# A change to a kernel

A Trainium2 kernel in raw Bass. Each change is traced through the code before it is run; then its result is given, and at the end why.

## The inputs

From the reference program:

~~~python
kernel_name = 'mk_cond_resid_d2_seqx_r4_4a8c89'
_drawn_inputs = setup_inputs
def setup_inputs(seed: int=0):
    np.random.seed(seed)
    _w = jnp.asarray
    def _rec_inputs():
        import jax
        import jax.numpy as jnp
        _rk = jax.random.key(seed)
        x = -7.109e-05 + 0.9999 * jax.random.normal(jax.random.fold_in(_rk, 1), (128, 64, 512), jnp.float32)
        _lenS = 64 - jax.random.randint(jax.random.fold_in(_rk, 7), (128,), 0, max(1, 64 // 4) + 1, jnp.int32)
        _lenS2 = 64 - jax.random.randint(jax.random.fold_in(_rk, 8), (128,), 0, max(1, 64 // 4) + 1, jnp.int32)
        itok_B_0_7 = jax.random.randint(jax.random.fold_in(_rk, 11), (128,), 0, 8, jnp.int32)
        itok_B_1_198 = jax.random.randint(jax.random.fold_in(_rk, 12), (128,), 1, 199, jnp.int32)
        return (x, itok_B_0_7, itok_B_1_198)
    x, itok_B_0_7, itok_B_1_198 = _rec_inputs()
    def _L0_cond_setup():
        import jax, jax.numpy as jnp
        import numpy as np
        B, C, D, T, N_SUBJECTS = (128, 64, 64, 512, 8)
        key = jax.random.key(seed)
        kx, ks, kw = jax.random.split(key, 3)
        x = jax.random.normal(kx, (B, C, T), dtype=jnp.float32)
        subjects = jax.random.randint(ks, (B,), 0, N_SUBJECTS, dtype=jnp.int64)
        weights = jax.random.normal(kw, (N_SUBJECTS, C, D), dtype=jnp.float32) * (1.0 / C ** 0.5)
        return {'x': x, 'subjects': subjects, 'weights': weights}
    _L0_cond_all = _L0_cond_setup()
    _L0_cond_in = {k: v for k, v in _L0_cond_all.items() if k in ('weights',)}
    del _L0_cond_all
    def _L1_cond_setup():
        import jax, jax.numpy as jnp
        import numpy as np
        B, C, T = (128, 64, 512)
        S, D = (200, 64)
        key = jax.random.key(seed)
        k1, k2, k3 = jax.random.split(key, 3)
        x = jax.random.normal(k1, (B, C, T), dtype=jnp.float32)
        conditions = jax.random.randint(k2, (B,), 0, S, dtype=jnp.int64)
        weights = jax.random.normal(k3, (S, C, D), dtype=jnp.float32) / jnp.sqrt(jnp.float32(C))
        return {'x': x, 'conditions': conditions, 'weights': weights}
    _L1_cond_all = _L1_cond_setup()
    _L1_cond_in = {k: v for k, v in _L1_cond_all.items() if k in ('weights',)}
    del _L1_cond_all
    return {'x': x, 'itok_B_0_7': itok_B_0_7, 'itok_B_1_198': itok_B_1_198, 'L0_cond_weights': _L0_cond_in['weights'], 'L1_cond_weights': _L1_cond_in['weights']}
def setup_inputs(seed=0):
    import zlib
    import numpy as np
    out = dict(_drawn_inputs(seed))
    spreads = {}
    factors = {}
    for name, (base, spread) in spreads.items():
        noise = np.random.default_rng([zlib.crc32(name.encode()), seed]).standard_normal(out[name].shape)
        drawn = base * np.exp(spread * noise) if base else spread * noise
        out[name] = jnp.asarray(drawn.astype(out[name].dtype))
    for name, factor in factors.items():
        out[name] = (out[name] * factor).astype(out[name].dtype)
    return out
~~~

## The kernel

This version passes the check below.

~~~python
import concourse.bass as bass
from concourse import mybir
from contextlib import ExitStack
def kernel_body(
    nc: bass.Bass,
    x_dram: bass.AP,
    subject_dram: bass.AP,
    cond_dram: bass.AP,
    w0_dram: bass.AP,
    w1_dram: bass.AP,
    out_dram: bass.AP,
):
    fp32 = mybir.dt.float32
    i32 = mybir.dt.int32
    ALU = mybir.AluOpType
    B, C, T = x_dram.shape
    S0 = w0_dram.shape[0]
    P = 2 * C
    J = 2
    Q = C // J
    SLOT = 4
    SLOTS = B // SLOT
    UNIT = 2 * SLOT
    UNITS = B // UNIT
    BANK = 512
    assert B == P and T == BANK and UNIT * C == BANK
    ROWS = S0 * C // P
    BLOCKS = [(0, 1), (1, 1), (2, 2), (4, 2), (6, 2), (8, 4), (12, 4)]
    M_COLUMNS = 4
    M_RING = 8
    M_BANK = 6
    Y_RING = 3
    TURN = 8
    TURNS = C // TURN
    W1_RING = 4
    EARLY = 2
    POOL = mybir.EngineType.Pool
    DVE = mybir.EngineType.DVE
    HALVES = [slice(0, C), slice(C, P)]
    QUARTERS = [slice(r * Q, (r + 1) * Q) for r in range(SLOT)]
    x_view = x_dram.rearrange("(s b) (p j) t -> (b p) s (j t)", b=SLOT, j=J)
    out_view = out_dram.rearrange("(s b) (q i) t -> (b q) s (i t)", b=SLOT, i=J)
    ctx = ExitStack()
    with ctx:
        def sb(name, shape, dt):
            return ctx.enter_context(nc.sbuf_tensor(name, shape, dt))
        def sem(name):
            return ctx.enter_context(nc.semaphore(name))
        xy = sb("xy", [P, SLOTS, J * T], fp32)
        w0_rows = sb("w0_rows", [P, ROWS, C], fp32)
        w0t = sb("w0t", [P, S0 * C], fp32)
        w1_rows = sb("w1_rows", [B, C, C], fp32)
        w1 = sb("w1", [P, UNITS * SLOT, C], fp32)
        w0b = sb("w0b", [P, UNITS * SLOT, C], fp32)
        m_diag = sb("m_diag", [P, 2, M_RING, J, P], fp32)
        ident = sb("ident", [P, P], fp32)
        cond = sb("cond", [B, 1], i32)
        subjects = sb("subjects", [1, B], i32)
        psum = ctx.enter_context(nc.psum_tensor("psum", [P, 8, BANK], fp32))
        w0_psum = psum[0:C, 7, :]
        s_cond = sem("s_cond")
        s_subjects = sem("s_subjects")
        s_w0_rows = sem("s_w0_rows")
        s_gather = sem("s_gather")
        s_gather_sent = sem("s_gather_sent")
        s_m_clear = sem("s_m_clear")
        s_zeros = sem("s_zeros")
        s_ident = sem("s_ident")
        s_w0_turned = sem("s_w0_turned")
        s_w0t = sem("s_w0t")
        s_w1_plus = sem("s_w1_plus")
        s_w1_turned = sem("s_w1_turned")
        s_w1_v = sem("s_w1_v")
        s_w1_s = sem("s_w1_s")
        s_w0b = sem("s_w0b")
        s_w0b_early = sem("s_w0b_early")
        s_m_psum = sem("s_m_psum")
        s_m_v = sem("s_m_v")
        s_m_s = sem("s_m_s")
        s_y_psum = sem("s_y_psum")
        s_y_v = sem("s_y_v")
        s_y_s = sem("s_y_s")
        s_x = [sem(f"s_x{n}") for n in range(UNITS)]
        s_out = [sem(f"s_out{n}") for n in range(UNITS)]
        block = ctx.enter_context(nc.Block())
        @block.sync
        def _(sp):
            def load(s, n):
                sp.dma_start(xy[:, s:s + n, :], x_view[:, s:s + n, :]).then_inc(s_x[s // 2], 16)
            sp.dma_start(cond[:, :], cond_dram.rearrange("(b o) -> b o", o=1)).then_inc(s_cond, 16)
            load(0, 2)
            load(2, 1)
            sp.wait_ge(s_gather_sent, 1)
            load(3, 1)
            for v in range(2, UNITS):
                load(2 * v, 2)
            for v in range(UNITS):
                sp.wait_ge(s_y_v, 4 * (v + 1))
                sp.wait_ge(s_y_s, 4 * (v + 1))
                sp.dma_start(out_view[:, 2 * v:2 * v + 2, :], xy[:, 2 * v:2 * v + 2, :]).then_inc(s_out[v], 16)
            for v in range(UNITS):
                sp.wait_ge(s_out[v], 16)
        @block.gpsimd
        def _(pool):
            nc.gpsimd.memset(ident[:, :], 0.0).then_inc(s_zeros, 1)
            pool.wait_ge(s_zeros, 1)
            nc.gpsimd.affine_select(out=ident[:, :], in_=ident[:, :], compare_op=ALU.not_equal, fill=1.0,
                                    base=0, pattern=[[-1, P]], channel_multiplier=1).then_inc(s_ident, 1)
            pool.wait_ge(s_cond, 16)
            nc.gpsimd.indirect_dma_start(
                out=w1_rows[:, :, :].rearrange("b d e -> b (d e)"), out_offset=None,
                in_=w1_dram.rearrange("s d e -> s (d e)"),
                in_offset=bass.IndirectOffsetOnAxis(ap=cond[:, 0:1], axis=0),
                engine_sem=s_gather_sent).then_inc(s_gather, 16)
            pool.wait_ge(s_subjects, 16)
            for first in range(EARLY * UNIT, B, 2 * UNIT):
                _, picked = nc.values_load_multi_w_load_instructions(
                    subjects[0:1, first:first + 2 * UNIT], engines=(POOL,), min_val=0, max_val=S0 - 1,
                    skip_runtime_bounds_check_because="subjects index the 8 matrices")
                if first == EARLY * UNIT:
                    pool.wait_ge(s_gather, 16)
                    pool.wait_ge(s_w0t, 4)
                for n in range(2 * UNIT):
                    v, odd, r = (first + n) // UNIT, n // SLOT % 2, n % SLOT
                    nc.gpsimd.tensor_copy(w0b[HALVES[odd], v * SLOT + r, :],
                                          w0t[HALVES[odd], bass.ds(picked[n] * C, C)]).then_inc(s_w0b, 1)
        @block.tensor
        def _(pe):
            pe.wait_ge(s_ident, 1)
            pe.wait_ge(s_w0_rows, 16)
            for z in range(ROWS):
                last = nc.tensor.transpose(w0_psum[:, z * P:(z + 1) * P], w0_rows[:, z, :], ident[:, :])
            last.then_inc(s_w0_turned, 1)
            of = ident[:, :].rearrange("q (v o r) -> q o v r", o=2, r=SLOT)
            pe.wait_ge(s_w1_plus, 1)
            for n in range(TURNS):
                if n >= W1_RING:
                    before = n - W1_RING
                    pe.wait_ge((s_w1_v, s_w1_s)[before % 2], before // 2 + 1)
                for z in range(TURN):
                    for odd, rows in enumerate(HALVES):
                        last = nc.tensor.matmul(psum[rows, n % W1_RING, z * C:(z + 1) * C],
                                                w1_rows[:, :, n * TURN + z], of[:, odd, :, :],
                                                start=True, stop=True)
                last.then_inc(s_w1_turned, 1)
            def products(k):
                first, n = BLOCKS[k]
                if first + n <= EARLY:
                    pe.wait_ge(s_w0b_early, UNIT * (first + n))
                else:
                    pe.wait_ge(s_w0b, UNIT * (first + n - EARLY))
                if k >= 1:
                    pe.wait_ge(s_m_v, SLOT * k)
                    pe.wait_ge(s_m_s, SLOT * k)
                for v in range(first, first + n):
                    for j in range(J):
                        for r in range(SLOT):
                            for odd, rows in enumerate(HALVES):
                                at = (v % M_COLUMNS * J + j) * C
                                last = nc.tensor.matmul(psum[QUARTERS[r], M_BANK + odd, at:at + C],
                                                        w0b[rows, v * SLOT + r, j * Q:(j + 1) * Q],
                                                        w1[rows, v * SLOT + r, :], start=True, stop=True)
                last.then_inc(s_m_psum, 1)
            def apply(k):
                first, n = BLOCKS[k]
                pe.wait_ge(s_m_v, SLOT * (k + 1))
                pe.wait_ge(s_m_s, SLOT * (k + 1))
                for s in range(2 * first, 2 * (first + n)):
                    v, odd = s // 2, s % 2
                    pe.wait_ge(s_x[v], 32 if v == 1 else 16)
                    if s >= Y_RING:
                        pe.wait_ge(s_y_v, 2 * (s - Y_RING + 1))
                        pe.wait_ge(s_y_s, 2 * (s - Y_RING + 1))
                    for j in range(J):
                        for h, rows in enumerate(HALVES):
                            last = nc.tensor.matmul(psum[:, 2 * (s % Y_RING) + h, :],
                                                    m_diag[rows, odd, v % M_RING, j, :],
                                                    xy[rows, s, j * T:(j + 1) * T],
                                                    start=j == 0, stop=j == J - 1)
                    last.then_inc(s_y_psum, 1)
            pe.wait_ge(s_w1_v, TURNS // 2)
            pe.wait_ge(s_w1_s, TURNS // 2)
            products(0)
            for k in range(len(BLOCKS)):
                if k + 1 < len(BLOCKS):
                    products(k + 1)
                apply(k)
        def copy_w1(eng, copy, done, n):
            eng.wait_ge(s_w1_turned, n + 1)
            part = slice(n * TURN // J, (n + 1) * TURN // J)
            copy(w1[:, :, :].rearrange("q p (i e) -> q p i e", i=J)[:, :, :, part],
                 psum[:, n % W1_RING, :].rearrange("q (y i p) -> q p i y", i=J, p=UNITS * SLOT)).then_inc(done, 1)
        def copy_m(eng, copy, done, odd, k):
            first, n = BLOCKS[k]
            eng.wait_ge(s_m_psum, k + 1)
            if first + n > M_RING:
                eng.wait_ge(s_y_psum, 2 * (first + n - M_RING))
            at = first % M_COLUMNS * J * C
            for r, rows in enumerate(QUARTERS):
                to = m_diag[rows, odd, first % M_RING:first % M_RING + n, :, :].rearrange(
                    "q v j (i b e) -> q b (v j) i e", i=J, b=2)
                copy(to[:, r % 2, :, :, :],
                     psum[rows, M_BANK + odd, at:at + n * J * C].rearrange("q (w i e) -> q w i e", i=J, e=Q)
                     ).then_inc(done, 1)
        def copy_y(eng, copy, done, i, s):
            eng.wait_ge(s_y_psum, s + 1)
            for h, rows in enumerate(HALVES):
                copy(xy[rows, s, i * T:(i + 1) * T], psum[HALVES[i], 2 * (s % Y_RING) + h, :]).then_inc(done, 1)
        def copies(eng, copy, w1_done, m_done, y_done, odd):
            for n in range(odd, TURNS, 2):
                copy_w1(eng, copy, w1_done, n)
            eng.wait_ge(s_m_clear, 1)
            copy_m(eng, copy, m_done, odd, 0)
            copy_m(eng, copy, m_done, odd, 1)
            for k, (first, n) in enumerate(BLOCKS):
                for s in range(2 * first, 2 * (first + n)):
                    copy_y(eng, copy, y_done, odd, s)
                if k + 2 < len(BLOCKS):
                    copy_m(eng, copy, m_done, odd, k + 2)
        @block.vector
        def _(dve):
            dve.wait_ge(s_gather_sent, 1)
            nc.vector.memset(m_diag[:, :, :, :, :], 0.0).then_inc(s_m_clear, 1)
            dve.wait_ge(s_ident, 1)
            dve.wait_ge(s_subjects, 16)
            dve.wait_ge(s_w0_turned, 1)
            turned = w0_psum.rearrange("q (y j s k) -> q j s k y", y=J, j=J, s=S0)
            one = ident[0:C, 0:C].rearrange("q (o k y j) -> q j o k y", o=1, y=J, j=J)
            for rows in HALVES:
                for j in range(J):
                    nc.vector.tensor_tensor(
                        w0t[rows, :].rearrange("q (s j k y) -> q j s k y", s=S0, j=J, y=J)[:, j, :, :, :],
                        turned[:, j, :, :, :],
                        one[:, j, :, :, :].to_broadcast((C, S0, Q // J, J)), ALU.add).then_inc(s_w0t, 1)
            _, picked = nc.values_load_multi_w_load_instructions(
                subjects[0:1, 0:EARLY * UNIT], engines=(DVE,), min_val=0, max_val=S0 - 1,
                skip_runtime_bounds_check_because="subjects index the 8 matrices")
            dve.wait_ge(s_w0t, 4)
            for n in range(EARLY * UNIT):
                v, odd, r = n // UNIT, n // SLOT % 2, n % SLOT
                nc.vector.tensor_copy(w0b[HALVES[odd], v * SLOT + r, :],
                                      w0t[HALVES[odd], bass.ds(picked[n] * C, C)]).then_inc(s_w0b_early, 1)
            dve.wait_ge(s_gather, 16)
            diagonal = w1_rows[:, :, :].rearrange("b d e -> b (d e)")[:, ::C + 1]
            nc.vector.tensor_scalar_add(diagonal, diagonal, 1.0).then_inc(s_w1_plus, 1)
            copies(dve, nc.vector.tensor_copy, s_w1_v, s_m_v, s_y_v, 0)
        @block.scalar
        def _(act):
            act.dma_start(w0_rows[:, :, :], w0_dram.rearrange("s (k j) d -> (s k) j d", j=ROWS)
                          ).then_inc(s_w0_rows, 16)
            act.dma_start(subjects[:, :], subject_dram.rearrange("(o b) -> o b", o=1)).then_inc(s_subjects, 16)
            copies(act, nc.scalar.copy, s_w1_s, s_m_s, s_y_s, 1)
_INS = ['x', 'itok_B_0_7', 'itok_B_1_198', 'L0_cond_weights', 'L1_cond_weights']
_OUTS = [((128, 64, 512), 'float32')]
def kernel(**inputs):
    import numpy as _np
    import concourse.bacc as _bacc
    from concourse import mybir as _mybir
    from concourse.bass_utils import run_bass_kernel_spmd as _run
    nc = _bacc.Bacc("TRN2", target_bir_lowering=False, num_devices=1)
    arrays, args = {}, []
    for name in _INS:
        a = _np.ascontiguousarray(inputs[name])
        arrays[f"in_{name}_dram"] = a
        args.append(nc.dram_tensor(f"in_{name}_dram", a.shape, _mybir.dt.from_np(a.dtype), kind="ExternalInput").ap())
    for i, (shape, dtype) in enumerate(_OUTS):
        dt = _mybir.dt.from_np(_np.dtype(dtype))
        args.append(nc.dram_tensor(f"out_{i}_dram", shape, dt, kind="ExternalOutput").ap())
    kernel_body(nc, *args)
    r = _run(nc, [arrays], core_ids=[0])
    got = tuple(r.results[0][f"out_{i}_dram"] for i in range(len(_OUTS)))
    return got[0]
~~~

## The check

Each version is built for the chip and then run in the instruction-level simulator with its race detector on. The run must end, and the outputs must be finite and agree with the reference within bounds. A version can fail by a data race, a semaphore race, a deadlock, NaN or inf, wrong values, a read of memory that it has not written, or a refusal by the build. The simulator fills memory that was never written with NaN and refuses most reads of bytes that still belong to an earlier tile. The race detector takes semaphore waits and drains, with what follows from them, as order. Queue order serves between TensorE's matmuls and transposes, except in the row-tile case below; on another engine it does not order a compute instruction's write after an earlier compute instruction's read, whatever the distance. It also counts as data races, when nothing orders them, two engines on one PSUM bank and 32-partition quadrant, reads included; two matmuls from different row tiles of one tiling mode into one bank and quadrant; and two Pool instructions in which different Q7 cores both read or both write the same 16 partitions, the cores being counted from each operand's start partition. A wait on an engine's compute instruction covers its earlier compute instructions. Most reads of SBUF or PSUM bytes last written under another tensor's name are refused, padding included.

## Change 1, to the kernel above

~~~diff
--- before.py
+++ after.py
@@ -32,7 +32,7 @@
     Y_RING = 3
     TURN = 8
     TURNS = C // TURN
-    W1_RING = 4
+    W1_RING = 3
     EARLY = 2
     POOL = mybir.EngineType.Pool
     DVE = mybir.EngineType.DVE
@@ -54,6 +54,7 @@
         w0b = sb("w0b", [P, UNITS * SLOT, C], fp32)
         m_diag = sb("m_diag", [P, 2, M_RING, J, P], fp32)
         ident = sb("ident", [P, P], fp32)
+        mask = sb("mask", [P, 2], fp32)
         cond = sb("cond", [B, 1], i32)
         subjects = sb("subjects", [1, B], i32)
         psum = ctx.enter_context(nc.psum_tensor("psum", [P, 8, BANK], fp32))
@@ -63,7 +64,7 @@
         s_w0_rows = sem("s_w0_rows")
         s_gather = sem("s_gather")
         s_gather_sent = sem("s_gather_sent")
-        s_m_clear = sem("s_m_clear")
+        s_mask = sem("s_mask")
         s_zeros = sem("s_zeros")
         s_ident = sem("s_ident")
         s_w0_turned = sem("s_w0_turned")
@@ -106,6 +107,11 @@
             pool.wait_ge(s_zeros, 1)
             nc.gpsimd.affine_select(out=ident[:, :], in_=ident[:, :], compare_op=ALU.not_equal, fill=1.0,
                                     base=0, pattern=[[-1, P]], channel_multiplier=1).then_inc(s_ident, 1)
+            nc.gpsimd.memset(mask[:, :], 0.0).then_inc(s_zeros, 1)
+            pool.wait_ge(s_zeros, 2)
+            for r, rows in enumerate(QUARTERS):
+                nc.gpsimd.memset(mask[rows, r % 2:r % 2 + 1], 1.0).then_inc(s_mask, 1)
+            pool.wait_ge(s_mask, SLOT)
             pool.wait_ge(s_cond, 16)
             nc.gpsimd.indirect_dma_start(
                 out=w1_rows[:, :, :].rearrange("b d e -> b (d e)"), out_offset=None,
@@ -131,17 +137,15 @@
             for z in range(ROWS):
                 last = nc.tensor.transpose(w0_psum[:, z * P:(z + 1) * P], w0_rows[:, z, :], ident[:, :])
             last.then_inc(s_w0_turned, 1)
-            of = ident[:, :].rearrange("q (v o r) -> q o v r", o=2, r=SLOT)
             pe.wait_ge(s_w1_plus, 1)
             for n in range(TURNS):
                 if n >= W1_RING:
-                    before = n - W1_RING
-                    pe.wait_ge((s_w1_v, s_w1_s)[before % 2], before // 2 + 1)
+                    pe.wait_ge(s_w1_v, J * (n - W1_RING + 1))
+                    pe.wait_ge(s_w1_s, J * (n - W1_RING + 1))
                 for z in range(TURN):
-                    for odd, rows in enumerate(HALVES):
-                        last = nc.tensor.matmul(psum[rows, n % W1_RING, z * C:(z + 1) * C],
-                                                w1_rows[:, :, n * TURN + z], of[:, odd, :, :],
-                                                start=True, stop=True)
+                    bank = 2 * (n % W1_RING) + z // 4
+                    last = nc.tensor.transpose(psum[0:C, bank, (z % 4) * B:(z % 4 + 1) * B],
+                                               w1_rows[:, :, n * TURN + z], ident[:, :])
                 last.then_inc(s_w1_turned, 1)
             def products(k):
                 first, n = BLOCKS[k]
@@ -150,8 +154,8 @@
                 else:
                     pe.wait_ge(s_w0b, UNIT * (first + n - EARLY))
                 if k >= 1:
-                    pe.wait_ge(s_m_v, SLOT * k)
-                    pe.wait_ge(s_m_s, SLOT * k)
+                    pe.wait_ge(s_m_v, 2 * k)
+                    pe.wait_ge(s_m_s, 2 * k)
                 for v in range(first, first + n):
                     for j in range(J):
                         for r in range(SLOT):
@@ -163,8 +167,8 @@
                 last.then_inc(s_m_psum, 1)
             def apply(k):
                 first, n = BLOCKS[k]
-                pe.wait_ge(s_m_v, SLOT * (k + 1))
-                pe.wait_ge(s_m_s, SLOT * (k + 1))
+                pe.wait_ge(s_m_v, 2 * (k + 1))
+                pe.wait_ge(s_m_s, 2 * (k + 1))
                 for s in range(2 * first, 2 * (first + n)):
                     v, odd = s // 2, s % 2
                     pe.wait_ge(s_x[v], 32 if v == 1 else 16)
@@ -178,49 +182,50 @@
                                                     xy[rows, s, j * T:(j + 1) * T],
                                                     start=j == 0, stop=j == J - 1)
                     last.then_inc(s_y_psum, 1)
-            pe.wait_ge(s_w1_v, TURNS // 2)
-            pe.wait_ge(s_w1_s, TURNS // 2)
+            pe.wait_ge(s_w1_v, J * TURNS)
+            pe.wait_ge(s_w1_s, J * TURNS)
             products(0)
             for k in range(len(BLOCKS)):
                 if k + 1 < len(BLOCKS):
                     products(k + 1)
                 apply(k)
-        def copy_w1(eng, copy, done, n):
+        def copy_w1(eng, copy, done, odd, n):
             eng.wait_ge(s_w1_turned, n + 1)
+            bank = 2 * (n % W1_RING)
             part = slice(n * TURN // J, (n + 1) * TURN // J)
-            copy(w1[:, :, :].rearrange("q p (i e) -> q p i e", i=J)[:, :, :, part],
-                 psum[:, n % W1_RING, :].rearrange("q (y i p) -> q p i y", i=J, p=UNITS * SLOT)).then_inc(done, 1)
-        def copy_m(eng, copy, done, odd, k):
+            turned = psum[0:C, bank:bank + 2, :].rearrange("q y (z i v o r) -> q o i v r (y z)", z=2, i=J, o=2, r=SLOT)
+            to = w1[HALVES[odd], :, :].rearrange("q (v r) (i e) -> q i v r e", r=SLOT, i=J)
+            for i in range(J):
+                copy(to[:, i, :, :, part], turned[:, odd, i, :, :, :]).then_inc(done, 1)
+        def copy_m(eng, scale, done, odd, k):
             first, n = BLOCKS[k]
             eng.wait_ge(s_m_psum, k + 1)
             if first + n > M_RING:
                 eng.wait_ge(s_y_psum, 2 * (first + n - M_RING))
             at = first % M_COLUMNS * J * C
-            for r, rows in enumerate(QUARTERS):
-                to = m_diag[rows, odd, first % M_RING:first % M_RING + n, :, :].rearrange(
-                    "q v j (i b e) -> q b (v j) i e", i=J, b=2)
-                copy(to[:, r % 2, :, :, :],
-                     psum[rows, M_BANK + odd, at:at + n * J * C].rearrange("q (w i e) -> q w i e", i=J, e=Q)
-                     ).then_inc(done, 1)
+            to = m_diag[:, odd, first % M_RING:first % M_RING + n, :, :].rearrange(
+                "q v j (i b e) -> q b (v j) i e", i=J, b=2)
+            for b in range(2):
+                scale(to[:, b, :, :, :],
+                      psum[:, M_BANK + odd, at:at + n * J * C].rearrange("q (w i e) -> q w i e", i=J, e=Q),
+                      mask[:, b:b + 1]).then_inc(done, 1)
         def copy_y(eng, copy, done, i, s):
             eng.wait_ge(s_y_psum, s + 1)
             for h, rows in enumerate(HALVES):
                 copy(xy[rows, s, i * T:(i + 1) * T], psum[HALVES[i], 2 * (s % Y_RING) + h, :]).then_inc(done, 1)
-        def copies(eng, copy, w1_done, m_done, y_done, odd):
-            for n in range(odd, TURNS, 2):
-                copy_w1(eng, copy, w1_done, n)
-            eng.wait_ge(s_m_clear, 1)
-            copy_m(eng, copy, m_done, odd, 0)
-            copy_m(eng, copy, m_done, odd, 1)
+        def copies(eng, copy, scale, w1_done, m_done, y_done, odd):
+            for n in range(TURNS):
+                copy_w1(eng, copy, w1_done, odd, n)
+            eng.wait_ge(s_mask, SLOT)
+            copy_m(eng, scale, m_done, odd, 0)
+            copy_m(eng, scale, m_done, odd, 1)
             for k, (first, n) in enumerate(BLOCKS):
                 for s in range(2 * first, 2 * (first + n)):
                     copy_y(eng, copy, y_done, odd, s)
                 if k + 2 < len(BLOCKS):
-                    copy_m(eng, copy, m_done, odd, k + 2)
+                    copy_m(eng, scale, m_done, odd, k + 2)
         @block.vector
         def _(dve):
-            dve.wait_ge(s_gather_sent, 1)
-            nc.vector.memset(m_diag[:, :, :, :, :], 0.0).then_inc(s_m_clear, 1)
             dve.wait_ge(s_ident, 1)
             dve.wait_ge(s_subjects, 16)
             dve.wait_ge(s_w0_turned, 1)
@@ -243,13 +248,13 @@
             dve.wait_ge(s_gather, 16)
             diagonal = w1_rows[:, :, :].rearrange("b d e -> b (d e)")[:, ::C + 1]
             nc.vector.tensor_scalar_add(diagonal, diagonal, 1.0).then_inc(s_w1_plus, 1)
-            copies(dve, nc.vector.tensor_copy, s_w1_v, s_m_v, s_y_v, 0)
+            copies(dve, nc.vector.tensor_copy, nc.vector.tensor_scalar_mul, s_w1_v, s_m_v, s_y_v, 0)
         @block.scalar
         def _(act):
             act.dma_start(w0_rows[:, :, :], w0_dram.rearrange("s (k j) d -> (s k) j d", j=ROWS)
                           ).then_inc(s_w0_rows, 16)
             act.dma_start(subjects[:, :], subject_dram.rearrange("(o b) -> o b", o=1)).then_inc(s_subjects, 16)
-            copies(act, nc.scalar.copy, s_w1_s, s_m_s, s_y_s, 1)
+            copies(act, nc.scalar.copy, nc.scalar.mul, s_w1_s, s_m_s, s_y_s, 1)
 _INS = ['x', 'itok_B_0_7', 'itok_B_1_198', 'L0_cond_weights', 'L1_cond_weights']
 _OUTS = [((128, 64, 512), 'float32')]
 def kernel(**inputs):
~~~

### Trace

1. Hunks in diff order.
- `W1_RING` goes from 4 to 3.
- New SBUF tensor `mask` of [128, 2] fp32.
- Semaphore `s_m_clear` is replaced by `s_mask`.
- Pool adds two stages of memset on `mask`, using `s_zeros` and `s_mask`.
- The PE W1 loop drops `of` and the two-half matmuls. It uses transposes into `psum[0:C, 2*(n%3)+z//4, ...]`, with new ring waits.
- The waits in `products` and `apply` change from `SLOT * k` to `2 * k`. The final W1 waits become `J * TURNS`.
- `copy_w1` gains `odd`, reads two banks and issues two copies.
- `copy_m` becomes two scaled writes over all 128 partitions.
- `copies` runs every n on both engines.
- The DVE memset of `m_diag` and its `s_gather_sent` wait go away.
- The call sites pass `tensor_scalar_mul` and `nc.scalar.mul`.

2. Ring and banks. With `W1_RING = 3`, n%3 gives bank pairs 0-1, 2-3 and 4-5. `w0_psum` is in bank 7 and the M products use banks 6 and 7, so the W1 turns never touch them. Each bank holds four transposes of B=128 fp32 columns, 4*128 = 512, which is one full bank. Each output stays inside its bank.

3. SBUF space. `mask` adds 8 bytes per partition. The large tensors are 128 KiB for `xy`, 16 KiB each for `w1_rows`, `w1`, `w0b` and `m_diag`, and about 4 KiB for the rest. That makes about 196 KiB against 208 usable, so the growth does not matter.

4. Mask on Pool. The zero memset increments `s_zeros` to 2, and `pool.wait_ge(s_zeros, 2)` stands before the ones. The earlier wait for 1 was passed before the second increment was issued, and no other engine waits on `s_zeros`. The ones memsets for r = 1, 2 and 3 start at partitions 32, 64 and 96, where the Q7 cores counted from the start partition differ from those of the full memset. The wait orders those pairs. The four ones memsets cover disjoint partitions. `s_mask` reaches 4, and both consumers wait for `SLOT` = 4. Rows r=0 and r=2 get the one in column 0, rows r=1 and r=3 in column 1, which matches the old `r % 2`.

5. Transposes. The input `w1_rows[:, :, e]` is 128 partitions by 64 elements of d at step 64. The output is 64 partitions by 128 batch columns, and `ident` is 128 by 128. The shapes agree with `psum[0:C, bank, ...]`. `s_ident` was waited for at the top of the PE block, and `s_w1_plus` gates the source. All of them use the same row tile from partition 0.

6. Is the index arithmetic of `copy_w1` right? Bank column = (z i v o r) with 2*2*16*2*4 = 512. Local z = 4y + 2z' + i, so the source column is 8n + 4y + 2z' + i. This is 2*(4n + 2y + z') + i. The destination slot is i with e = 4n + (2y + z'), and `part` is 4n to 4n+4. For n=0 it is 0:4 and for n=7 it is 28:32. The batch is 8v + 4o + r, with `odd` choosing o and the destination half. The merge (y z) has strides 512 and 256 with z=2, which fuses. The values are those the old code produced. Three free dims remain on each side, and the partition move 0-63 to 64-127 starts on a legal boundary.

7. Which engines now read the W1 banks, and when? The loop in `copies` is `for n in range(TURNS): copy_w1(eng, copy, w1_done, odd, n)` on both DVE and ACT. Each does `eng.wait_ge(s_w1_turned, n + 1)` and reads `psum[0:C, bank:bank + 2, :]`, with `odd` choosing only columns.
- n=0: DVE reads banks 0 and 1, partitions 0-63, columns with o=0. ACT reads banks 0 and 1, partitions 0-63, columns with o=1.
- n=4: n%3 = 1, and both read banks 2 and 3, partitions 0-63.
- n=7: n%3 = 1, banks 2 and 3 again, by both.
Before the change n was even on DVE and odd on ACT, so the two always held different banks.

8. Does anything order the pair? DVE's copy increments `s_w1_v` and ACT's increments `s_w1_s`. Only PE waits on these. Neither DVE nor ACT waits on the other's semaphore. Both are released by the same `s_w1_turned` value. For n=0 no ring wait intervenes either. The Trainium skill's PSUM page says that ScalarE and VectorE reads on one bank and quadrant collide, disjoint columns included, with an error and mostly wrong data. The check counts such reads as a data race. Quadrants 0 and 1 of banks 0 and 1 are thus touched by two unordered engines. Nothing closes this suspicion.

9. PE ring reuse. At n=3 PE waits for `J * 1` = 2 on both semaphores, which are the two copies of n=0 by each engine. At n=7 it waits for 10, meaning n=0..4 are finished, and n=4 used the same pair of banks. The final wait of 16 covers all 8 turns at 2 copies each. No deadlock arises, since each copy of n depends only on transpose n.

10. `copy_m`. Each call increments twice, so block k is finished at 2(k+1), which matches `2 * (k + 1)` in `apply` and `2 * k` in `products(k)`. DVE reads bank 6 and ACT bank 7, which are different banks. All four quarters of those columns are written by `products(k)` before `s_m_psum`, so full-partition reads find written data. Block 5 (first 8, n 4) has at = 0 and width 512, and lands in ring entries 0-3 after the `s_y_psum` wait of 8. The off-diagonal parts are finite values times 0, which replace the removed memset, and the two b writes cover all 128 columns of each entry. `m_diag` is therefore wholly written before it is read, and the removed `s_m_clear` has no remaining waiter.

11. Operands. `tensor_scalar_mul` with `mask[:, b:b + 1]` is a [P, 1] pointer scalar in SBUF with one PSUM tensor input, which is allowed. `nc.scalar.mul` with the same operand amounts to the per-partition scale that the ScalarE page describes. Whether the helper itself accepts an access pattern is not printed. `copy_y` is unchanged: the engines read different halves of one bank. The first writes to banks 0-3 by `apply(0)` follow the waits for 16.

12. Removal of the DVE `s_gather_sent` wait. It fed only the memset, and `s_gather` is still waited for before the diagonal add. `w1_rows` stays ordered.

13. Weighing. Waits, indices and zero masking all hold. The one fault is in step 8: from n=0 on, DVE and ACT read the same two banks and the same quadrants with no order between them. It needs no unusual schedule, since both wait for the same event. The forecast is a data race reported as a PSUM bank conflict in `copy_w1`; a build refusal of `nc.scalar.mul` is a small residual possibility.

Verdict before the run: it fails with a data race (chance of passing: 3 in 100).

### Result

The version failed with a data race.

~~~text
PsumBankConflict: PSUM bank conflict (core 0): Activation READ(psum) and the earlier DVE READ(psum) both use PSUM bank 0, partitions 0-31, and nothing orders them: the earlier instruction is DVE instruction #23 and engine Activation is only synchronized with DVE instructions through #21.
Prior Instruction I-2050 : DVE TensorCopy out=[dt.float32@w1_set+32:[[4096, 64], [64, 64], [1, 4]]] in=[dt.float32@psum_set+128:[[4096, 64], [8, 16], [1, 4], [256, 4]]]  update:S[s_w1_v]++1
Current Instruction I-2197 : ACT TensorCopy wait:S[s_w1_turned]>=1 out=[dt.float32@w1_set+262144:[[4096, 64], [64, 64], [1, 4]]] in=[dt.float32@psum_set+4:[[4096, 64], [8, 16], [1, 4], [256, 4]]]  update:S[s_w1_s]++1
~~~

## Trying a fix

Step 8 found it: DVE #23, offset 128 bytes aside, and Activation's wait s_w1_turned>=1 copy are both turn 0 of `copy_w1`, reading bank 0, partitions 0-31. Giving each engine its own bank of the pair removes the shared access while both still serve every turn.

~~~diff
--- before.py
+++ after.py
@@ -141,6 +141,6 @@
             for n in range(TURNS):
                 if n >= W1_RING:
-                    pe.wait_ge(s_w1_v, J * (n - W1_RING + 1))
-                    pe.wait_ge(s_w1_s, J * (n - W1_RING + 1))
+                    pe.wait_ge(s_w1_v, 2 * J * (n - W1_RING + 1))
+                    pe.wait_ge(s_w1_s, 2 * J * (n - W1_RING + 1))
                 for z in range(TURN):
                     bank = 2 * (n % W1_RING) + z // 4
@@ -183,6 +183,6 @@
                                                     start=j == 0, stop=j == J - 1)
                     last.then_inc(s_y_psum, 1)
-            pe.wait_ge(s_w1_v, J * TURNS)
-            pe.wait_ge(s_w1_s, J * TURNS)
+            pe.wait_ge(s_w1_v, 2 * J * TURNS)
+            pe.wait_ge(s_w1_s, 2 * J * TURNS)
             products(0)
             for k in range(len(BLOCKS)):
@@ -192,10 +192,12 @@
         def copy_w1(eng, copy, done, odd, n):
             eng.wait_ge(s_w1_turned, n + 1)
-            bank = 2 * (n % W1_RING)
-            part = slice(n * TURN // J, (n + 1) * TURN // J)
-            turned = psum[0:C, bank:bank + 2, :].rearrange("q y (z i v o r) -> q o i v r (y z)", z=2, i=J, o=2, r=SLOT)
-            to = w1[HALVES[odd], :, :].rearrange("q (v r) (i e) -> q i v r e", r=SLOT, i=J)
-            for i in range(J):
-                copy(to[:, i, :, :, part], turned[:, odd, i, :, :, :]).then_inc(done, 1)
+            bank = 2 * (n % W1_RING) + odd
+            at = n * TURN // J + 2 * odd
+            part = slice(at, at + 2)
+            turned = psum[0:C, bank, :].rearrange("q (z i v o r) -> q o i v r z", z=2, i=J, o=2, r=SLOT)
+            for o, rows in enumerate(HALVES):
+                to = w1[rows, :, :].rearrange("q (v r) (i e) -> q i v r e", r=SLOT, i=J)
+                for i in range(J):
+                    copy(to[:, i, :, :, part], turned[:, o, i, :, :, :]).then_inc(done, 1)
         def copy_m(eng, scale, done, odd, k):
             first, n = BLOCKS[k]
~~~

During the turns DVE reads only banks 0, 2 and 4 and ACT only 1, 3 and 5, so the copies share no bank. Each engine now makes four copies a turn; the ring waits become 4, 8 and so on, and the final wait 32. Column e is 4n + 2*odd + z, so the slices fill `w1` once. The remaining risk is a later fault in the masked `copy_m`, which has not yet been seen to run to its end. Chance of passing: 88 in 100.

The patched version passed the check.

The pass confirms that one bank per engine cures the conflict and that `copy_m` and the new counts hold in the check; the patched version was not run on a chip. No order is added. Given up are larger copies: four per engine and turn, not two.

"offset 128 bytes aside" is false. 128 counts fp32 elements: that DVE copy has `i` = 1, the ACT copy `i` = 0.

## Why change 1 failed

The deciding rule, on the Trainium skill's PSUM page and in the check, is that two engines may not use one bank and 32-partition quadrant at once, reads and disjoint columns included. Before the change, turn parity kept DVE on banks 0 and 2 and ACT on banks 1 and 3. A chip would be harmed too if the reads overlap: the page reports measured collision errors and mostly wrong data.

The trace in hindsight. Steps 7 and 8 decided it, and the reported pair is the one forecast.

Step 6 is false in "Three free dims remain on each side": the message prints two for `out`, `[64, 64], [1, 4]`, because v and r fuse, and three for `in`.

Step 11 left open whether `nc.scalar.mul` accepts `mask[:, b:b + 1]`. The patched version keeps that call and passed, so the doubt is settled for the build and the simulator. The trace named no second fault, and the patched version showed none.

To carry over. When a change lets two engines share the evacuation of PSUM, list the bank and quadrant that each engine uses per turn. Where both use the same one, look for waits, direct or through a third engine, that order one access before the other; a shared producer semaphore alone releases both.
